# A change to a kernel

A Trainium2 kernel in raw Bass. Each change is traced through the code before it is run; then its result is given, and at the end why.

## The kernel

This version passes the check below. Parts that the changes do not touch are left out, as marked.

~~~python
from contextlib import ExitStack
import concourse.bass as bass
from concourse import mybir
ALU = mybir.AluOpType
ACT = mybir.ActivationFunctionType
AX_X = mybir.AxisListType.X
F32 = mybir.dt.float32
BF16 = mybir.dt.bfloat16
I32 = mybir.dt.int32
P = 128
W_K = 12.0
EPS = 1e-12
LAYERS = 2
def ge(eng, sem, value):
    if isinstance(value, int) and value <= 0:
        return
    eng.wait_ge(sem, value)
def recommender_program(nc, items, inputs, alias, features, adj_row, adj_col, adj_val, emb,
                        w_1, w_2, glu1_w, glu1_b, glu2_w, out):
    B, L = items.shape
    N, D = emb.shape
    E = adj_row.shape[0]
    BT = B // P
    BUCKET = 256
    NB = -(-N // BUCKET)
    ROWS = NB * BUCKET
    COLS = E // P
    TAIL = E - COLS * P
    C = 8
    SG = 8
    GR = -(-(COLS + 1) // (C * SG))
    R = 4
    NK = -(-(SG * C * P + NB * (R - 1)) // (R * P))
    LC = NK * R
    ECOLS = (GR * SG + 2) * C
    T = 24
    NT = -(-((E + GR * NB * (R - 1) + NB * (P - 1)) // P) // T) * T
    NST = NT // T
    Q = 4
    FAR = float(2 ** 20)
    SR, PR = 8, 4
    assert NST % 2 == 0 and SG % Q == 0 and D == P and 0 < TAIL < P and T % SR == 0 and SR % PR == 0
    LOOP = 2 * min(NST // 2 - 1, L // 2, NB // 2)
    LG = 4
    NG = -(-L // LG)
    PART = -(-NB // NG)
    NS = -(-N // 512)
    REM = N - (NS - 1) * 512
    TW = -(-NT // 3)
    with ExitStack() as ctx:
        def sb(name, shape, dt=F32):
            return ctx.enter_context(nc.sbuf_tensor(name, shape, dt))
        def sem(name):
            return ctx.enter_context(nc.semaphore(name))
        slots = nc.dram_tensor("sorted_edges", [NT * P // R, 2 * R], F32).ap()
        table1 = nc.dram_tensor("table1", [ROWS, D], F32).ap()
        combined = nc.dram_tensor("combined", [ROWS, D], F32).ap()
        acc = sb("acc", [P, ROWS])
# ... lines 59 to 61 left out
        def carve(base, words, dt=F32):
            v = base[:, at[0]:at[0] + words]
            at[0] += words
            return v if dt == F32 else v.bitcast(dt)
# ... lines 66 to 99 left out
        nh1 = carve(big, L * P)
        xT = carve(big, 2 * LG * P).rearrange("p (s n) -> p s n", s=2)
        ysum = carve(big, 2 * LG * P).rearrange("p (s n) -> p s n", s=2)
        nh2 = carve(big, 2 * LG * P).rearrange("p (s n) -> p s n", s=2)
        hsum = carve(big, 4 * D).rearrange("p (s d) -> p s d", s=4)
        hrow = carve(big, D)
        hsT = carve(big, P)
        bias2 = carve(big, P)
        beta = carve(big, L)
        sess = carve(big, 4 * D).rearrange("p (s d) -> p s d", s=4)
        selT = carve(big, P)
        junk = carve(big, D)
        rown = carve(big, 8)
        assert at[0] <= ROWS
        seq = ring[:, :].rearrange("p (h l d) -> p h l d", h=2, l=L)
        stage = sb("stage", [P, 4 * 512 * 2])
        ostage = stage[:, :].rearrange("p (s n) -> p s n", s=4)
        gnr = sb("gnr", [P, 2, 2, D])
        ident = sb("ident", [P, P])
# ... lines 119 to 127 left out
        sqj = sb("sqj", [P, 2, D])
        tot = sb("tot", [P, NB])
        ginv2 = sb("ginv2", [P, 2 * NB])
# ... lines 131 to 171 left out
        ssq = sb("ssq", [P, 2 * NB])
        ginv = sb("ginv", [P, 2 * NB])
        w1a = sb("w1a", [D, D])
        w1b = sb("w1b", [D, D])
# ... lines 176 to 178 left out
        g1T = sb("g1T", [D, D])
        g2T = sb("g2T", [D, D])
        b1c = sb("b1c", [D, 1])
# ... lines 182 to 184 left out
        bank = [ctx.enter_context(nc.psum_tensor(f"bank{i}", [P, 512], F32)) for i in range(8)]
        def octv(b):
            return bank[b][:, 0:NB * C].rearrange("p (b t) -> p b t", t=C)
# ... lines 188 to 194 left out
        s_v = sem("s_v")
# ... lines 196 to 239 left out
        s_ssq = sem("s_ssq")
# ... lines 241 to 246 left out
        s_nrm = sem("s_nrm")
        s_gi = sem("s_gi")
# ... lines 249 to 252 left out
        s_sq = s_g[0:2 * NG]
        s_x = sem("s_x")
        s_xc = sem("s_xc")
        s_hs = sem("s_hs")
        s_hT = sem("s_hT")
        s_z = sem("s_z")
        s_th = sem("s_th")
        s_hsc = sem("s_hsc")
        s_p2 = sem("s_p2")
        s_b2 = sem("s_b2")
        s_y = sem("s_y")
        s_ya = sem("s_ya")
        s_sg = sem("s_sg")
        s_bt = sem("s_bt")
        s_bm = sem("s_bm")
        s_ss = sem("s_ss")
        s_sn = sem("s_sn")
        s_sT = sem("s_sT")
        s_sTc = sem("s_sTc")
        s_sc = sem("s_sc")
        s_sca = sem("s_sca")
        s_scv = sem("s_scv")
        s_out = [sem(f"s_out{i}") for i in range(4)]
        block = ctx.enter_context(nc.Block())
        GRP = 7
# ... lines 278 to 285 left out
        def _(sp):
            sp.wait_ge(s_init, 3)
            for n, (dst, src) in enumerate(((e_row, adj_row), (e_col, adj_col), (e_val, adj_val))):
                sp.dma_start(dst[:, 0:COLS], src[0:COLS * P].rearrange("(p t) -> p t", t=COLS)).then_inc(s_edge, 16)
                sp.dma_start(dst[0:TAIL, COLS:COLS + 1],
                             src[COLS * P:E].rearrange("(p t) -> p t", t=1)).then_inc(s_edge, 16)
            sp.wait_ge(s_cst, 1)
            sp.dma_start(slots.rearrange("(p x) w -> p (x w)", p=P), acc[:, 0:NT * 2]).then_inc(s_zero, 16)
            sp.wait_ge(s_free, GR + 2)
            lines = slots.rearrange("(j x) w -> j (x w)", x=P // R)
            full = NT // P
            sp.dma_start(big[:, 0:full * 2 * P].rearrange("p (m w) -> p m w", m=full),
                         lines[0:full * P, :].rearrange("(m p) w -> p m w", p=P)).then_inc(s_meta, 16)
            sp.dma_start(big[0:NT - full * P, full * 2 * P:(full + 1) * 2 * P], lines[full * P:NT, :]
                         ).then_inc(s_meta, 16)
            for r in range(NB // GRP):
                sp.wait_ge(s_t1a, (GRP * (r + 1) + 1) // 2)
                sp.wait_ge(s_t1v, (GRP * (r + 1)) // 2)
                a, b = 2 * GRP * r, 2 * GRP * (r + 1)
                sp.dma_start(tab[0][:, a:b, :], big_rows[:, a:b, :]).then_inc(s_t1w, 16)
            sp.wait_ge(s_t1w, 16 * (NB // GRP))
            sp.dma_start(big_rows[:, 0:emb_full, :],
                         emb[0:emb_full * P, :].rearrange("(g p) d -> p g d", p=P)).then_inc(s_eld, 16)
            sp.wait_ge(s_fz, 1)
            sp.dma_start(big_rows[0:emb_rest, emb_full, :], emb[emb_full * P:N, :]).then_inc(s_eld, 16)
            sp.wait_ge(s_ec, NB)
            sp.dma_start(big_rows[0:emb_rest, emb_full, :], features[emb_full * P:N, :]).then_inc(s_fld, 16)
            sp.dma_start(big_rows[:, 0:emb_full, :],
                         features[0:emb_full * P, :].rearrange("(g p) d -> p g d", p=P)).then_inc(s_fld, 16)
            for r in range(NB // GRP):
                sp.wait_ge(s_cmb, GRP * (r + 1))
                a, b = 2 * GRP * r, 2 * GRP * (r + 1)
                sp.dma_start(tab[1][:, a:b, :], ring_rows[:, a:b, :]).then_inc(s_cw, 16)
            for bt in range(BT):
                for q in range(-(-NS // 2)):
                    m = (-(-NS // 2)) * bt + q
                    sp.wait_ge(s_sca, m + 1)
                    if 2 * q + 1 < NS:
                        sp.wait_ge(s_scv, (NS // 2) * bt + q + 1)
                    a, b = 1024 * q, min(1024 * q + 1024, N)
                    sp.dma_start(out[bt * P:(bt + 1) * P, a:b], ostage[:, m % 4, 0:b - a]).then_inc(s_out[m % 4], 16)
            total = (-(-NS // 2)) * BT
            for i in range(4):
                sp.wait_ge(s_out[i], 16 * ((total - i + 3) // 4))
# ... lines 330 to 357 left out
            def opened(n, waits):
                pool.wait_ge(s_gate, n + 1)
                for s, v in waits:
                    ge(pool, s, v)
                pool.tensor_tensor(gate[:, 0:1], gate[:, 1:2], gate[:, 1:2], ALU.add).then_inc(s_gate, 1)
# ... lines 363 to 373 left out
            def gather_step(layer, source, c, h):
                opened(GR + NST * layer + c, [(s_mr, NST * layer + c + 1)] +
                       ([(s_mm, NT * layer + T * (c - 1))] if not (isinstance(c, int) and c < 2) else []))
                for u in range(T):
                    s = h * T + u
                    pool.indirect_dma_start(msg[:, s, :], None, source,
                                            bass.IndirectOffsetOnAxis(cring[:, s:s + 1], 0)).then_inc(s_g[s], 16)
# ... lines 381 to 399 left out
        def _(act):
# ... lines 401 to 410 left out
            act.copy(g1T[:, :], bank[5][:, 0:D]).then_inc(s_wTc, 1)
            act.copy(g2T[:, :], bank[5][:, D:2 * D]).then_inc(s_wTc, 1)
            act.copy(eT[:, :], bank[5][:, 2 * D:2 * D + L]).then_inc(s_wTc, 1)
            act.wait_ge(s_pos, 1)
            act.copy(posb[:, :], bank[6][:, 0:L]).then_inc(s_posc, 1)
            def evacuate():
                act.copy(moved[:, :, :].rearrange("p c w -> p w c"),
                         bank[4][:, 0:2 * LC].rearrange("p (w c) -> p w c", w=2)).then_inc(s_gev, 1)
# ... lines 419 to 437 left out
            for m in range(-(-NT // P)):
                w = min(P, NT - P * m)
                act.wait_ge(s_mtr, m + 1)
                act.copy(m_val[:, m * P:m * P + w], bank[2 + m % 2][:, 0:w]).then_inc(s_mta, 1)
            for g in range(0, NB, 2):
                act.wait_ge(s_t1, g + 1)
                act.copy(big[:, 2 * D * g:2 * D * (g + 1)], bank[5][:, 0:2 * D]).then_inc(s_t1a, 1)
            act.wait_ge(s_eld, 32)
            def emb_rows(c, h):
                act.wait_ge(s_eT, c + 1)
                act.copy(idle[:, h:h + 1], ones[:, 0:1])
                act.copy(gnr[:, h, :, :], big_rows[:, bass.ds(2 * c, 2), :]).then_inc(s_ec, 1)
            with act.Fori(0, LOOP // 2) as i:
                for h in range(2):
# ... lines 452 to 454 left out
            for g in range(NB):
                act.wait_ge(s_t2, g + 1)
                act.copy(acc[:, 2 * D * g:2 * D * (g + 1)], bank[5 + g % 2][:, 0:2 * D]).then_inc(s_g2r, 1)
            act.wait_ge(s_g2r, NB)
            for g in range(NB):
                for q in range(2):
                    ge(act, s_ssq, 2 * g + q - 1)
                    act.activation(sqj[:, q, :], acc[:, (2 * g + q) * D:(2 * g + q + 1) * D], ACT.Square,
                                   scale=1.0 / (LAYERS + 1), accum_out=ssq[:, 2 * g + q:2 * g + q + 1]).then_inc(s_ssq, 1)
            act.wait_ge(s_ssq, 2 * NB)
            act.activation(ginv[:, :], ssq[:, :], ACT.Sqrt).then_inc(s_nrm, 1)
            def normalise(k):
                if k == 0:
                    act.wait_ge(s_gi, 3)
                for g in range(PART * k, min(NB, PART * (k + 1))):
                    ge(act, s_gnT, g - 1)
                    for q in range(2):
                        last = act.activation(gnr[:, g % 2, q, :], acc[:, (2 * g + q) * D:(2 * g + q + 1) * D], ACT.Copy,
                                              scale=ginv2[:, 2 * g + q:2 * g + q + 1])
                    last.then_inc(s_gn, 1)
            def tanh_step(bt, k):
                m, w = NG * bt + k, min(LG, L - LG * k)
                act.wait_ge(s_z, m + 1)
                ge(act, s_y, NG * (bt - 1) + k + 1)
                for j in range(w):
                    l = LG * k + j
                    last = act.activation(nh1[:, l * P:(l + 1) * P], bank[2 + m % 2][:, j * P:(j + 1) * P],
                                          ACT.Tanh, bias=posb[:, L - 1 - l:L - l])
                last.then_inc(s_th, 1)
            def read_in(bt, k):
                if bt == BT:
                    return
                m, w = NG * bt + k, min(LG, L - LG * k)
                if k < NG:
                    act.wait_ge(s_x, m + 1)
                    ge(act, s_z, m - 1)
                    act.copy(xT[:, m % 2, 0:w * P], bank[m % 2][:, 0:w * P]).then_inc(s_xc, 1)
                if k:
                    tanh_step(bt, k - 1)
            for k in range(NG + 1):
                read_in(0, k)
                normalise(k)
            for bt in range(BT):
                act.wait_ge(s_hT, bt + 1)
                act.copy(hsT[:, :], bank[4][:, P:2 * P]).then_inc(s_hsc, 1)
                for k in range(NG):
                    m, w = NG * bt + k, min(LG, L - LG * k)
                    act.wait_ge(s_ya, m + 1)
                    ge(act, s_bt, m - 1)
                    act.activation(nh2[:, m % 2, 0:w * P], ysum[:, m % 2, 0:w * P], ACT.Sigmoid).then_inc(s_sg, 1)
                    if k % 4 == 3:
                        read_in(bt + 1, k // 4)
                act.wait_ge(s_sn, 5 * bt + 1)
                act.activation(rown[:, 1:2], rown[:, 0:1], ACT.Sqrt).then_inc(s_sn, 1)
                for n in range(NS):
                    if n % 2:
                        if NG // 4 + n // 2 <= NG:
                            read_in(bt + 1, NG // 4 + n // 2)
                        continue
                    m = (-(-NS // 2)) * bt + n // 2
                    w = 512 if n < NS - 1 else REM
                    act.wait_ge(s_sc, NS * bt + n + 1)
                    ge(act, s_out[m % 4], 16 * (m // 4))
                    act.copy(ostage[:, m % 4, 0:w], bank[5][:, 0:w]).then_inc(s_sca, 1)
        @block.vector
        def _(dve):
# ... lines 521 to 528 left out
            def link(ins):
                chain[0] += 1
                ins.then_inc(s_v, 1)
                dve.wait_ge(s_v, chain[0])
            dve.wait_ge(s_edge, 96)
            dve.wait_ge(s_init, 5)
# ... lines 535 to 538 left out
            with dve.Fori(0, GR) as g:
# ... lines 540 to 544 left out
                dve.wait_ge(s_h, SG * (g + 1) + Q)
                dve.tensor_copy(gcnt[:, bass.ds(g, 1), :], bank[4][:, 0:NB].unsqueeze(1)).then_inc(s_red, 1)
            dve.wait_ge(s_red, GR + 1)
            link(dve.tensor_scalar(gpad_i[:, :, :], gcnt[:, :, :], float(R - 1), None, ALU.add))
# ... lines 549 to 585 left out
            def build(n, h):
                dve.tensor_tensor(oh[:, h, :, :], iota_bc[:, :, :],
                                  bkt[:, bass.ds(n * C, C)].unsqueeze(1).broadcast_to([P, NB, C]),
                                  ALU.is_equal).then_inc(s_oh, 1)
            def hot_columns(n, r):
                dve.wait_ge(s_val, C * n + 1)
                dve.tensor_tensor(hot_c[:, r, :, :], iota_c[:, :, :],
                                  place_c[:, r % 2, :].unsqueeze(1).broadcast_to([P, LC, C]), ALU.is_equal).then_inc(s_hc, 1)
            def hot_partitions(n, r, part):
                t = slice(part * C // 2, (part + 1) * C // 2)
                if part == 0:
                    dve.wait_ge(s_pm, n + 1)
                dve.tensor_tensor(at_p[:, r, t, :], iota_p[:, :].unsqueeze(1).broadcast_to([P, C // 2, P]),
                                  place_p[:, r % 2, t].unsqueeze(2).broadcast_to([P, C // 2, P]),
                                  ALU.is_equal).then_inc(s_hp, 1)
# ... lines 601 to 626 left out
            def targets(g, part):
                if part == 0:
                    dve.tensor_copy(dsnow[:, :], dscol[:, bass.ds(g, 1)])
                    dve.tensor_scalar(begun[0:NB + 1, :], block_at[0:NB + 1, :], lscol[:, bass.ds(g, 1)], None,
                                      ALU.is_ge).then_inc(s_bg, 1)
                else:
                    dve.wait_ge(s_dst, g + 1)
                    dve.wait_ge(s_free, g + 2)
                    dve.tensor_tensor(block_to[:, :], bank[7][:, 0:NK], block_id[:, :], ALU.add).then_inc(s_to, 1)
# ... lines 636 to 664 left out
            def fetch(c, h, layer):
                dve.tensor_copy(mlo[:, h * T:(h + 1) * T], m_lo[:, bass.ds(c * T, T)])
                dve.tensor_copy(mval[:, h * T:(h + 1) * T], m_val[:, bass.ds(c * T, T)])
                dve.tensor_copy(cring[:, h * T:(h + 1) * T], m_col[:, bass.ds(c * T, T)]).then_inc(s_mr, 1)
            def one_hot(u):
                dve.tensor_scalar(onehot[:, u % SR, :], iota_r[:, :], mlo[:, u:u + 1], mval[:, u:u + 1],
                                  ALU.is_equal, ALU.mult).then_inc(s_S, 1)
            def session_inputs():
                dve.wait_ge(s_sess, 48)
                dve.tensor_copy(al_f[:, :, :], al_i[:, :, :])
                link(dve.tensor_copy(it_f[:, :, :], it_i[:, :, :]))
                link(dve.tensor_scalar(it_n[:, :, :], it_f[:, :, :], 0.0, float(N), ALU.is_lt, ALU.mult))
                link(dve.tensor_tensor(it_f[:, :, :], it_f[:, :, :], it_n[:, :, :], ALU.add))
                link(dve.tensor_scalar(it_n[:, :, :], it_f[:, :, :], 0.0, float(N - 1), ALU.max, ALU.min))
                link(dve.tensor_scalar(mask[:, :, :], in_i[:, :, :], 0.0, None, ALU.not_equal))
                link(dve.tensor_reduce(mcnt[:, :], mask[:, :, :], AX_X, ALU.add))
                link(dve.reciprocal(mrec[:, :], mcnt[:, :]))
                for bt in range(BT):
                    link(dve.tensor_scalar(maskn[:, bt, :], mask[:, bt, :], mrec[:, bt:bt + 1], None, ALU.mult))
            def session_rows(l, v):
                dve.wait_ge(s_v, v + l)
                for bt in range(BT):
                    last = dve.scalar_tensor_tensor(junkl[:, bt, :], iota_l[:, :], al_f[:, bt, bass.ds(l, 1)],
                                                    it_n[:, bt, :], ALU.is_equal, ALU.mult,
                                                    accum_out=sidf[:, bass.ds(l, 1), bt])
                last.then_inc(s_v, 1)
            def add_embeddings(c, h):
                dve.wait_ge(s_eT, c + 3)
                dve.wait_ge(s_acc, NT + T * (c + 1) + 1)
                dve.tensor_tensor(acc[:, bass.ds(2 * D * c, 2 * D)], acc[:, bass.ds(2 * D * c, 2 * D)],
                                  bank[5 + h][:, 0:2 * D], ALU.add).then_inc(s_ea, 1)
            def round_step(layer, c, h, last=False):
                if not last:
                    fetch(c + 1, 1 - h, layer)
                for u in range(T):
                    j = NT * layer + T * c + u
                    dve.wait_ge(s_mm, j + 1)
                    if not last or u + SR < T:
                        if u + SR == T:
                            dve.wait_ge(s_mr, NST * layer + c + 2)
                        one_hot((h * T + u + SR) % (2 * T))
                    off = dve.value_load(tile_off[0:1, bass.ds(T * c + u, 1)], min_val=0, max_val=ROWS - BUCKET)
                    dve.wait_ge(s_acc, j + 1)
                    if layer and u == 0:
                        dve.wait_ge(s_ea, c + 2 if not isinstance(c, int) else min(c, NB) + 2)
                    dve.tensor_tensor(acc[:, bass.ds(off, BUCKET)], acc[:, bass.ds(off, BUCKET)],
                                      bank[u % PR][:, 0:BUCKET], ALU.add).then_inc(s_acc, 1)
                if layer == 0 and not (isinstance(c, int) and c >= L):
                    session_rows(c, v1)
# ... lines 714 to 717 left out
            for layer in range(LAYERS):
                if layer:
                    dve.wait_ge(s_mm, NT)
                fetch(0, 0, layer)
                dve.wait_ge(s_mr, NST * layer + 1)
                for u in range(SR):
                    one_hot(u)
# ... lines 725 to 734 left out
                if layer == 0:
                    chain[0] += L
                    dve.wait_ge(s_v, chain[0])
                    dve.tensor_copy(sidi[:, :, :], sidf[:, :, :]).then_inc(s_sid, 1)
                    for g in range(1, NB, 2):
# ... lines 740 to 743 left out
            dve.wait_ge(s_fld, 32)
            dve.wait_ge(s_mm, LAYERS * NT)
            for g in range(NB):
                cols = slice(2 * D * g, 2 * D * (g + 1))
                dve.wait_ge(s_g2r, g + 1)
                dve.scalar_tensor_tensor(ring[:, cols], acc[:, cols], 1.0 / (LAYERS + 1), big[:, cols],
                                         ALU.mult, ALU.add).then_inc(s_cmb, 1)
            dve.wait_ge(s_nrm, 1)
            dve.tensor_scalar(ginv[:, :], ginv[:, :], EPS, None, ALU.max).then_inc(s_gi, 1)
            dve.wait_ge(s_gi, 1)
            dve.reciprocal(ginv[:, :], ginv[:, :]).then_inc(s_gi, 1)
            dve.wait_ge(s_gi, 2)
            dve.tensor_scalar(ginv2[:, :], ginv[:, :], 1.0 / (LAYERS + 1), None, ALU.mult).then_inc(s_gi, 1)
            def operand(k):
                for g in range(PART * k, min(NB, PART * (k + 1))):
                    dve.wait_ge(s_gnT, g + 1)
                    dve.tensor_copy(acc[:, 2 * D * g:2 * D * (g + 1)], bank[5 + g % 2][:, 0:2 * D]).then_inc(s_gnc, 1)
            dve.wait_ge(s_cw, 16 * (NB // GRP))
            def read_in(bt, k):
                if bt == BT or k == NG:
                    return
                dve.wait_ge(s_sq[bt % 2 * NG + k], 16 * (NST + min(LG, L - LG * k) * (bt // 2 + 1)))
                dve.wait_ge(s_v, chain[0])
                for l in range(LG * k, min(L, LG * k + LG)):
                    if l >= 2:
                        dve.wait_ge(s_v, h_at[l - 2])
                        last = dve.scalar_tensor_tensor(hsum[:, l % 4, :], seq[:, bt % 2, l, :],
                                                        maskn[:, bt, l:l + 1], hsum[:, (l - 2) % 4, :],
                                                        ALU.mult, ALU.add)
                    else:
                        last = dve.tensor_scalar(hsum[:, l, :], seq[:, bt % 2, l, :], maskn[:, bt, l:l + 1],
                                                 None, ALU.mult)
                    last.then_inc(s_v, 1)
                    chain[0] += 1
                    h_at[l] = chain[0]
                if k == NG - 1:
                    dve.wait_ge(s_v, chain[0])
                    if bt:
                        dve.wait_ge(s_hT, bt)
                    dve.tensor_tensor(hrow[:, :], hsum[:, (L - 1) % 4, :], hsum[:, (L - 2) % 4, :],
                                      ALU.add).then_inc(s_hs, 1)
            def weigh(bt, k):
                m, w = NG * bt + k, min(LG, L - LG * k)
                dve.wait_ge(s_bt, m + 1)
                dve.tensor_tensor(beta[:, LG * k:LG * k + w], bank[(4, 7)[m % 2]][:, 0:w],
                                  mask[:, bt, LG * k:LG * k + w], ALU.mult).then_inc(s_bm, 1)
                dve.wait_ge(s_bm, m + 1)
                for l in range(LG * k, LG * k + w):
                    if l >= 2:
                        dve.wait_ge(s_v, e_at[l - 2])
                        last = dve.scalar_tensor_tensor(sess[:, l % 4, :], seq[:, bt % 2, l, :], beta[:, l:l + 1],
                                                        sess[:, (l - 2) % 4, :], ALU.mult, ALU.add)
                    else:
                        last = dve.tensor_scalar(sess[:, l, :], seq[:, bt % 2, l, :], beta[:, l:l + 1], None, ALU.mult)
                    last.then_inc(s_v, 1)
                    chain[0] += 1
                    e_at[l] = chain[0]
            h_at, e_at = {}, {}
            for k in range(NG):
                read_in(0, k)
                operand(k)
            for bt in range(BT):
                dve.wait_ge(s_p2, bt + 1)
                dve.tensor_scalar(bias2[:, :], bank[7][:, P:2 * P], b1c[:, 0:1], None, ALU.add).then_inc(s_b2, 1)
                dve.wait_ge(s_b2, bt + 1)
                for k in range(NG):
                    m, w = NG * bt + k, min(LG, L - LG * k)
                    dve.wait_ge(s_y, m + 1)
                    ge(dve, s_sg, m - 1)
                    dve.tensor_tensor(ysum[:, m % 2, 0:w * P].rearrange("p (l n) -> p l n", n=P),
                                      bank[5 + m % 2][:, 0:w * P].rearrange("p (l n) -> p l n", n=P),
                                      bias2[:, :].unsqueeze(1).broadcast_to([P, w, P]), ALU.add).then_inc(s_ya, 1)
                    if k:
                        weigh(bt, k - 1)
                    if k % 4 == 3:
                        read_in(bt + 1, k // 4)
                weigh(bt, NG - 1)
                dve.wait_ge(s_v, chain[0])
                dve.tensor_tensor(junk[:, :], sess[:, (L - 1) % 4, :], sess[:, (L - 2) % 4, :], ALU.add).then_inc(s_ss, 1)
                dve.wait_ge(s_ss, bt + 1)
                dve.tensor_tensor_reduce(sess[:, 0, :], junk[:, :], junk[:, :], 1.0, 0.0, ALU.mult, ALU.add,
                                         rown[:, 0:1]).then_inc(s_sn, 1)
                dve.wait_ge(s_sn, 5 * bt + 2)
                dve.tensor_scalar(rown[:, 2:3], rown[:, 1:2], EPS, None, ALU.max).then_inc(s_sn, 1)
                dve.wait_ge(s_sn, 5 * bt + 3)
                dve.reciprocal(rown[:, 3:4], rown[:, 2:3]).then_inc(s_sn, 1)
                dve.wait_ge(s_sn, 5 * bt + 4)
                dve.tensor_scalar(sess[:, 1, :], junk[:, :], rown[:, 3:4], W_K, ALU.mult, ALU.mult).then_inc(s_sn, 1)
                dve.wait_ge(s_sT, bt + 1)
                dve.tensor_copy(selT[:, :], bank[4][:, 2 * P:3 * P]).then_inc(s_sTc, 1)
                for n in range(1, NS, 2):
                    m = (-(-NS // 2)) * bt + n // 2
                    dve.wait_ge(s_sc, NS * bt + n + 1)
                    ge(dve, s_out[m % 4], 16 * (m // 4))
                    dve.tensor_copy(ostage[:, m % 4, 512:1024], bank[6][:, :]).then_inc(s_scv, 1)
                    if NG // 4 + n // 2 <= NG:
                        read_in(bt + 1, NG // 4 + n // 2)
        @block.tensor
        def _(pe):
            pe.wait_ge(s_wts, 112)
            pe.wait_ge(s_cst, 14)
            pe.transpose(bank[5][:, 0:D], g1[:, :], ident[:, :]).then_inc(s_wT, 1)
            pe.transpose(bank[5][:, D:2 * D], g2[:, :], ident[:, :]).then_inc(s_wT, 1)
            pe.transpose(bank[5][:, 2 * D:2 * D + L], erow[:, :], ident[0:L, 0:L]).then_inc(s_wT, 1)
            pe.wait_ge(s_wTc, 3)
            pe.matmul(bank[6][:, 0:L], w1a[:, :], eT[:, :], start=True, stop=True).then_inc(s_pos, 1)
            pe.wait_ge(s_posc, 1)
            pe.sem_inc(s_h, Q)
# ... lines 852 to 885 left out
            def permute(n, s):
                r = (s - 2) % Q
                for t in range(C):
                    if t % (C // 2) == 0:
                        pe.wait_ge(s_hp, 2 * n + t // (C // 2) + 1)
                    pe.wait_ge(s_val, C * (n + 2) + t + 2)
                    last = pe.matmul(bank[4][:, 0:2 * LC], at_p[:, r, t, :],
                                     at_c[:, r, t, :, :].rearrange("p w c -> p (w c)"),
                                     start=(s == 2 and t == 0), stop=(s == 1 and t == C - 1),
                                     skip_group_check=True)
                last.then_inc(s_pm, 1)
# ... lines 897 to 925 left out
            def transpose_embeddings(c, h):
                pe.wait_ge(s_ec, c + 1)
                pe.wait_ge(s_ea, c + 1)
                for q in range(2):
                    last = pe.transpose(bank[5 + h][:, q * D:(q + 1) * D], gnr[:, h, q, :], ident[:, :])
                last.then_inc(s_eT, 1)
            def products(layer, c, it, h):
                for u in range(T):
                    j = NT * layer + T * c + u
                    pe.wait_ge(s_g[h * T + u], 16 * ((NST // 2) * layer + it + 1))
                    pe.wait_ge(s_S, j + 1)
                    ge(pe, s_acc, j + 2 - PR)
                    pe.matmul(bank[u % PR][:, 0:BUCKET], msg[:, h * T + u, :], onehot[:, u % SR, :],
                              start=True, stop=True).then_inc(s_mm, 1)
            for layer in range(LAYERS):
                if layer == 1:
# ... lines 942 to 958 left out
                for g in range(NB):
# ... lines 960 to 966 left out
                    last.then_inc((s_t1, s_t2)[layer], 1)
            def operand(k):
                for g in range(PART * k, min(NB, PART * (k + 1))):
                    pe.wait_ge(s_gn, g + 1)
                    if g < 2:
                        pe.wait_ge(s_g2r, NB)
                    ge(pe, s_gnc, g - 1)
                    for q in range(2):
                        last = pe.transpose(bank[5 + g % 2][:, q * D:(q + 1) * D], gnr[:, g % 2, q, :], ident[:, :])
                    last.then_inc(s_gnT, 1)
            def first_product(bt, k):
                m, w = NG * bt + k, min(LG, L - LG * k)
                pe.wait_ge(s_xc, m + 1)
                ge(pe, s_th, m - 1)
                pe.matmul(bank[2 + m % 2][:, 0:w * P], w1b[:, :], xT[:, m % 2, 0:w * P],
                          start=True, stop=True).then_inc(s_z, 1)
            def read_in(bt, k):
                if bt == BT:
                    return
                m, w = NG * bt + k, min(LG, L - LG * k)
                if k < NG:
                    pe.wait_ge(s_sq[bt % 2 * NG + k], 16 * (NST + w * (bt // 2 + 1)))
                    ge(pe, s_xc, m - 1)
                    for j in range(w):
                        last = pe.transpose(bank[m % 2][:, j * P:(j + 1) * P], seq[:, bt % 2, LG * k + j, :],
                                            ident[:, :])
                    last.then_inc(s_x, 1)
                if k:
                    first_product(bt, k - 1)
            def read_out(bt, k):
                m, w = NG * bt + k, min(LG, L - LG * k)
                pe.wait_ge(s_sg, m + 1)
                ge(pe, s_bm, m - 1)
                for j in range(w):
                    last = pe.matmul(bank[(4, 7)[m % 2]][:, j:j + 1], nh2[:, m % 2, j * P:(j + 1) * P], w2c[:, :],
                                     start=True, stop=True)
                last.then_inc(s_bt, 1)
            for k in range(NG + 1):
                read_in(0, k)
                operand(k)
            for bt in range(BT):
                pe.wait_ge(s_hs, bt + 1)
                if bt:
                    pe.wait_ge(s_sTc, bt)
                pe.transpose(bank[4][:, P:2 * P], hrow[:, :], ident[:, :]).then_inc(s_hT, 1)
                pe.wait_ge(s_hsc, bt + 1)
                pe.matmul(bank[7][:, P:2 * P], g2T[:, :], hsT[:, :], start=True, stop=True).then_inc(s_p2, 1)
                for k in range(NG):
                    m, w = NG * bt + k, min(LG, L - LG * k)
                    pe.wait_ge(s_th, m + 1)
                    if k < 2:
                        pe.wait_ge(s_gnc, NB)
                        ge(pe, s_sca, (-(-NS // 2)) * bt)
                        ge(pe, s_scv, (NS // 2) * bt)
                    else:
                        pe.wait_ge(s_ya, m - 1)
                    pe.matmul(bank[5 + m % 2][:, 0:w * P], g1T[:, :], nh1[:, k * LG * P:(k * LG + w) * P],
                              start=True, stop=True).then_inc(s_y, 1)
                    if k:
                        if k == 1:
                            pe.wait_ge(s_b2, bt + 1)
                        read_out(bt, k - 1)
                    if k % 4 == 3:
                        read_in(bt + 1, k // 4)
                read_out(bt, NG - 1)
                pe.wait_ge(s_bm, NG * (bt + 1))
                pe.wait_ge(s_sn, 5 * (bt + 1))
                pe.transpose(bank[4][:, 2 * P:3 * P], sess[:, 1, :], ident[:, :]).then_inc(s_sT, 1)
                pe.wait_ge(s_sTc, bt + 1)
                for n in range(NS):
                    w = 512 if n < NS - 1 else REM
                    if n < 2:
                        pe.wait_ge(s_ya, NG * (bt + 1))
                    elif n % 2:
                        pe.wait_ge(s_scv, (NS // 2) * bt + n // 2)
                    else:
                        pe.wait_ge(s_sca, (-(-NS // 2)) * bt + n // 2)
                    pe.matmul(bank[5 + n % 2][:, 0:w], selT[:, :], acc[:, 512 * n:512 * n + w],
                              start=True, stop=True).then_inc(s_sc, 1)
                    if n % 2 and NG // 4 + n // 2 <= NG:
                        read_in(bt + 1, NG // 4 + n // 2)
_INS = ["r_items", "r_inputs", "r_alias_inputs", "L0_rec_item_features", "L0_rec_adj_row", "L0_rec_adj_col",
        "L0_rec_adj_val", "L0_rec_emb", "L0_rec_w_1", "L0_rec_w_2", "L0_rec_glu1_w", "L0_rec_glu1_b", "L0_rec_glu2_w"]
def kernel(**inputs):
    import numpy as _np
    import concourse.bacc as _bacc
    from concourse import mybir as _mybir
    from concourse.bass_utils import run_bass_kernel_spmd as _run
    nc = _bacc.Bacc("TRN2", target_bir_lowering=False, num_devices=1)
    arrays, args = {}, []
    for name in _INS:
        a = _np.ascontiguousarray(inputs[name])
        arrays[f"in_{name}"] = a
        args.append(nc.dram_tensor(f"in_{name}", a.shape, _mybir.dt.from_np(a.dtype), kind="ExternalInput").ap())
    shape = (inputs["r_items"].shape[0], inputs["L0_rec_emb"].shape[0])
    args.append(nc.dram_tensor("scores", shape, _mybir.dt.float32, kind="ExternalOutput").ap())
    recommender_program(nc, *args)
    r = _run(nc, [arrays], core_ids=[0])
    return r.results[0]["scores"]
~~~

## The check

Each version is built for the chip and then run in the instruction-level simulator with its race detector on. The run must end, and the outputs must be finite and agree with the reference within bounds. A version can fail by a data race, a semaphore race, a deadlock, NaN or inf, wrong values, a read of memory that it has not written, or a refusal by the build. The simulator fills memory that was never written with NaN and refuses most reads of bytes that still belong to an earlier tile.

## Change 1, to the kernel above

~~~diff
--- before.py
+++ after.py
@@ -46,6 +46,7 @@
     PART = -(-NB // NG)
     NS = -(-N // 512)
     REM = N - (NS - 1) * 512
+    assert PART * NG >= NB and 2 * NG >= NS
     TW = -(-NT // 3)
     with ExitStack() as ctx:
         def sb(name, shape, dt=F32):
@@ -456,13 +457,13 @@
                 act.wait_ge(s_t2, g + 1)
                 act.copy(acc[:, 2 * D * g:2 * D * (g + 1)], bank[5 + g % 2][:, 0:2 * D]).then_inc(s_g2r, 1)
             act.wait_ge(s_g2r, NB)
-            for g in range(NB):
-                for q in range(2):
-                    ge(act, s_ssq, 2 * g + q - 1)
-                    act.activation(sqj[:, q, :], acc[:, (2 * g + q) * D:(2 * g + q + 1) * D], ACT.Square,
-                                   scale=1.0 / (LAYERS + 1), accum_out=ssq[:, 2 * g + q:2 * g + q + 1]).then_inc(s_ssq, 1)
-            act.wait_ge(s_ssq, 2 * NB)
-            act.activation(ginv[:, :], ssq[:, :], ACT.Sqrt).then_inc(s_nrm, 1)
+            def squares(k):
+                for g in range(PART * k, min(NB, PART * (k + 1))):
+                    for q in range(2):
+                        ge(act, s_ssq, 2 * g + q - 1)
+                        act.activation(sqj[:, q, :], acc[:, (2 * g + q) * D:(2 * g + q + 1) * D], ACT.Square,
+                                       scale=1.0 / (LAYERS + 1), accum_out=ssq[:, 2 * g + q:2 * g + q + 1]
+                                       ).then_inc(s_ssq, 1)
             def normalise(k):
                 if k == 0:
                     act.wait_ge(s_gi, 3)
@@ -478,44 +479,44 @@
                 ge(act, s_y, NG * (bt - 1) + k + 1)
                 for j in range(w):
                     l = LG * k + j
-                    last = act.activation(nh1[:, l * P:(l + 1) * P], bank[2 + m % 2][:, j * P:(j + 1) * P],
+                    last = act.activation(nh1[:, l * P:(l + 1) * P], bank[1][:, j * P:(j + 1) * P],
                                           ACT.Tanh, bias=posb[:, L - 1 - l:L - l])
                 last.then_inc(s_th, 1)
             def read_in(bt, k):
-                if bt == BT:
+                if bt >= BT:
                     return
                 m, w = NG * bt + k, min(LG, L - LG * k)
                 if k < NG:
                     act.wait_ge(s_x, m + 1)
                     ge(act, s_z, m - 1)
-                    act.copy(xT[:, m % 2, 0:w * P], bank[m % 2][:, 0:w * P]).then_inc(s_xc, 1)
+                    act.copy(xT[:, m % 2, 0:w * P], bank[0][:, 0:w * P]).then_inc(s_xc, 1)
                 if k:
                     tanh_step(bt, k - 1)
             for k in range(NG + 1):
                 read_in(0, k)
-                normalise(k)
-            for bt in range(BT):
-                act.wait_ge(s_hT, bt + 1)
-                act.copy(hsT[:, :], bank[4][:, P:2 * P]).then_inc(s_hsc, 1)
+                squares(k)
+            act.wait_ge(s_ssq, 2 * NB)
+            act.activation(ginv[:, :], ssq[:, :], ACT.Sqrt).then_inc(s_nrm, 1)
+            for w in range(BT + 1):
                 for k in range(NG):
-                    m, w = NG * bt + k, min(LG, L - LG * k)
-                    act.wait_ge(s_ya, m + 1)
-                    ge(act, s_bt, m - 1)
-                    act.activation(nh2[:, m % 2, 0:w * P], ysum[:, m % 2, 0:w * P], ACT.Sigmoid).then_inc(s_sg, 1)
-                    if k % 4 == 3:
-                        read_in(bt + 1, k // 4)
-                act.wait_ge(s_sn, 5 * bt + 1)
-                act.activation(rown[:, 1:2], rown[:, 0:1], ACT.Sqrt).then_inc(s_sn, 1)
-                for n in range(NS):
-                    if n % 2:
-                        if NG // 4 + n // 2 <= NG:
-                            read_in(bt + 1, NG // 4 + n // 2)
-                        continue
-                    m = (-(-NS // 2)) * bt + n // 2
-                    w = 512 if n < NS - 1 else REM
-                    act.wait_ge(s_sc, NS * bt + n + 1)
-                    ge(act, s_out[m % 4], 16 * (m // 4))
-                    act.copy(ostage[:, m % 4, 0:w], bank[5][:, 0:w]).then_inc(s_sca, 1)
+                    if w < BT:
+                        m, n = NG * w + k, min(LG, L - LG * k) * P
+                        act.wait_ge(s_ya, m + 1)
+                        ge(act, s_bt, m - 1)
+                        act.activation(nh2[:, m % 2, 0:n], ysum[:, m % 2, 0:n], ACT.Sigmoid).then_inc(s_sg, 1)
+                    read_in(w + 1, k)
+                    if w == 0:
+                        normalise(k)
+                    elif 2 * k < NS:
+                        m = (-(-NS // 2)) * (w - 1) + k
+                        n = 512 if 2 * k < NS - 1 else REM
+                        act.wait_ge(s_sc, NS * (w - 1) + 2 * k + 1)
+                        ge(act, s_out[m % 4], 16 * (m // 4))
+                        act.copy(ostage[:, m % 4, 0:n], bank[5][:, 0:n]).then_inc(s_sca, 1)
+                read_in(w + 1, NG)
+                if w < BT:
+                    act.wait_ge(s_sn, 5 * w + 1)
+                    act.activation(rown[:, 1:2], rown[:, 0:1], ACT.Sqrt).then_inc(s_sn, 1)
         @block.vector
         def _(dve):
             dve.memset(e_row[:, COLS:ECOLS], -1).then_inc(s_init, 1)
@@ -748,19 +749,13 @@
                 dve.wait_ge(s_g2r, g + 1)
                 dve.scalar_tensor_tensor(ring[:, cols], acc[:, cols], 1.0 / (LAYERS + 1), big[:, cols],
                                          ALU.mult, ALU.add).then_inc(s_cmb, 1)
-            dve.wait_ge(s_nrm, 1)
-            dve.tensor_scalar(ginv[:, :], ginv[:, :], EPS, None, ALU.max).then_inc(s_gi, 1)
-            dve.wait_ge(s_gi, 1)
-            dve.reciprocal(ginv[:, :], ginv[:, :]).then_inc(s_gi, 1)
-            dve.wait_ge(s_gi, 2)
-            dve.tensor_scalar(ginv2[:, :], ginv[:, :], 1.0 / (LAYERS + 1), None, ALU.mult).then_inc(s_gi, 1)
             def operand(k):
                 for g in range(PART * k, min(NB, PART * (k + 1))):
                     dve.wait_ge(s_gnT, g + 1)
                     dve.tensor_copy(acc[:, 2 * D * g:2 * D * (g + 1)], bank[5 + g % 2][:, 0:2 * D]).then_inc(s_gnc, 1)
             dve.wait_ge(s_cw, 16 * (NB // GRP))
             def read_in(bt, k):
-                if bt == BT or k == NG:
+                if bt >= BT or k == NG:
                     return
                 dve.wait_ge(s_sq[bt % 2 * NG + k], 16 * (NST + min(LG, L - LG * k) * (bt // 2 + 1)))
                 dve.wait_ge(s_v, chain[0])
@@ -801,43 +796,53 @@
             h_at, e_at = {}, {}
             for k in range(NG):
                 read_in(0, k)
-                operand(k)
-            for bt in range(BT):
-                dve.wait_ge(s_p2, bt + 1)
-                dve.tensor_scalar(bias2[:, :], bank[7][:, P:2 * P], b1c[:, 0:1], None, ALU.add).then_inc(s_b2, 1)
-                dve.wait_ge(s_b2, bt + 1)
+            dve.wait_ge(s_nrm, 1)
+            dve.tensor_scalar(ginv[:, :], ginv[:, :], EPS, None, ALU.max).then_inc(s_gi, 1)
+            dve.wait_ge(s_gi, 1)
+            dve.reciprocal(ginv[:, :], ginv[:, :]).then_inc(s_gi, 1)
+            dve.wait_ge(s_gi, 2)
+            dve.tensor_scalar(ginv2[:, :], ginv[:, :], 1.0 / (LAYERS + 1), None, ALU.mult).then_inc(s_gi, 1)
+            for w in range(BT + 1):
+                if w < BT:
+                    dve.wait_ge(s_hT, w + 1)
+                    dve.tensor_copy(hsT[:, :], bank[4][:, P:2 * P]).then_inc(s_hsc, 1)
+                    dve.wait_ge(s_p2, w + 1)
+                    dve.tensor_scalar(bias2[:, :], bank[7][:, P:2 * P], b1c[:, 0:1], None, ALU.add).then_inc(s_b2, 1)
+                    dve.wait_ge(s_b2, w + 1)
                 for k in range(NG):
-                    m, w = NG * bt + k, min(LG, L - LG * k)
-                    dve.wait_ge(s_y, m + 1)
-                    ge(dve, s_sg, m - 1)
-                    dve.tensor_tensor(ysum[:, m % 2, 0:w * P].rearrange("p (l n) -> p l n", n=P),
-                                      bank[5 + m % 2][:, 0:w * P].rearrange("p (l n) -> p l n", n=P),
-                                      bias2[:, :].unsqueeze(1).broadcast_to([P, w, P]), ALU.add).then_inc(s_ya, 1)
-                    if k:
-                        weigh(bt, k - 1)
-                    if k % 4 == 3:
-                        read_in(bt + 1, k // 4)
-                weigh(bt, NG - 1)
-                dve.wait_ge(s_v, chain[0])
-                dve.tensor_tensor(junk[:, :], sess[:, (L - 1) % 4, :], sess[:, (L - 2) % 4, :], ALU.add).then_inc(s_ss, 1)
-                dve.wait_ge(s_ss, bt + 1)
-                dve.tensor_tensor_reduce(sess[:, 0, :], junk[:, :], junk[:, :], 1.0, 0.0, ALU.mult, ALU.add,
-                                         rown[:, 0:1]).then_inc(s_sn, 1)
-                dve.wait_ge(s_sn, 5 * bt + 2)
-                dve.tensor_scalar(rown[:, 2:3], rown[:, 1:2], EPS, None, ALU.max).then_inc(s_sn, 1)
-                dve.wait_ge(s_sn, 5 * bt + 3)
-                dve.reciprocal(rown[:, 3:4], rown[:, 2:3]).then_inc(s_sn, 1)
-                dve.wait_ge(s_sn, 5 * bt + 4)
-                dve.tensor_scalar(sess[:, 1, :], junk[:, :], rown[:, 3:4], W_K, ALU.mult, ALU.mult).then_inc(s_sn, 1)
-                dve.wait_ge(s_sT, bt + 1)
-                dve.tensor_copy(selT[:, :], bank[4][:, 2 * P:3 * P]).then_inc(s_sTc, 1)
-                for n in range(1, NS, 2):
-                    m = (-(-NS // 2)) * bt + n // 2
-                    dve.wait_ge(s_sc, NS * bt + n + 1)
-                    ge(dve, s_out[m % 4], 16 * (m // 4))
-                    dve.tensor_copy(ostage[:, m % 4, 512:1024], bank[6][:, :]).then_inc(s_scv, 1)
-                    if NG // 4 + n // 2 <= NG:
-                        read_in(bt + 1, NG // 4 + n // 2)
+                    if w < BT:
+                        m, n = NG * w + k, min(LG, L - LG * k)
+                        dve.wait_ge(s_y, m + 1)
+                        ge(dve, s_sg, m - 1)
+                        dve.tensor_tensor(ysum[:, m % 2, 0:n * P].rearrange("p (l n) -> p l n", n=P),
+                                          bank[2 + m % 2][:, 0:n * P].rearrange("p (l n) -> p l n", n=P),
+                                          bias2[:, :].unsqueeze(1).broadcast_to([P, n, P]), ALU.add).then_inc(s_ya, 1)
+                    if w and k == 0:
+                        dve.wait_ge(s_sT, w)
+                        dve.tensor_copy(selT[:, :], bank[4][:, 2 * P:3 * P]).then_inc(s_sTc, 1)
+                    if w < BT and k:
+                        weigh(w, k - 1)
+                    read_in(w + 1, k)
+                    if w == 0:
+                        operand(k)
+                    elif 2 * k + 1 < NS:
+                        m = (-(-NS // 2)) * (w - 1) + k
+                        dve.wait_ge(s_sc, NS * (w - 1) + 2 * k + 2)
+                        ge(dve, s_out[m % 4], 16 * (m // 4))
+                        dve.tensor_copy(ostage[:, m % 4, 512:1024], bank[6][:, :]).then_inc(s_scv, 1)
+                if w < BT:
+                    weigh(w, NG - 1)
+                    dve.wait_ge(s_v, chain[0])
+                    dve.tensor_tensor(junk[:, :], sess[:, (L - 1) % 4, :], sess[:, (L - 2) % 4, :], ALU.add).then_inc(s_ss, 1)
+                    dve.wait_ge(s_ss, w + 1)
+                    dve.tensor_tensor_reduce(sess[:, 0, :], junk[:, :], junk[:, :], 1.0, 0.0, ALU.mult, ALU.add,
+                                             rown[:, 0:1]).then_inc(s_sn, 1)
+                    dve.wait_ge(s_sn, 5 * w + 2)
+                    dve.tensor_scalar(rown[:, 2:3], rown[:, 1:2], EPS, None, ALU.max).then_inc(s_sn, 1)
+                    dve.wait_ge(s_sn, 5 * w + 3)
+                    dve.reciprocal(rown[:, 3:4], rown[:, 2:3]).then_inc(s_sn, 1)
+                    dve.wait_ge(s_sn, 5 * w + 4)
+                    dve.tensor_scalar(sess[:, 1, :], junk[:, :], rown[:, 3:4], W_K, ALU.mult, ALU.mult).then_inc(s_sn, 1)
         @block.tensor
         def _(pe):
             pe.wait_ge(s_wts, 112)
@@ -977,22 +982,17 @@
             def first_product(bt, k):
                 m, w = NG * bt + k, min(LG, L - LG * k)
                 pe.wait_ge(s_xc, m + 1)
-                ge(pe, s_th, m - 1)
-                pe.matmul(bank[2 + m % 2][:, 0:w * P], w1b[:, :], xT[:, m % 2, 0:w * P],
-                          start=True, stop=True).then_inc(s_z, 1)
-            def read_in(bt, k):
-                if bt == BT:
+                ge(pe, s_th, m)
+                pe.matmul(bank[1][:, 0:w * P], w1b[:, :], xT[:, m % 2, 0:w * P], start=True, stop=True).then_inc(s_z, 1)
+            def rows_in(bt, k):
+                if bt >= BT:
                     return
                 m, w = NG * bt + k, min(LG, L - LG * k)
-                if k < NG:
-                    pe.wait_ge(s_sq[bt % 2 * NG + k], 16 * (NST + w * (bt // 2 + 1)))
-                    ge(pe, s_xc, m - 1)
-                    for j in range(w):
-                        last = pe.transpose(bank[m % 2][:, j * P:(j + 1) * P], seq[:, bt % 2, LG * k + j, :],
-                                            ident[:, :])
-                    last.then_inc(s_x, 1)
-                if k:
-                    first_product(bt, k - 1)
+                pe.wait_ge(s_sq[bt % 2 * NG + k], 16 * (NST + w * (bt // 2 + 1)))
+                ge(pe, s_xc, m)
+                for j in range(w):
+                    last = pe.transpose(bank[0][:, j * P:(j + 1) * P], seq[:, bt % 2, LG * k + j, :], ident[:, :])
+                last.then_inc(s_x, 1)
             def read_out(bt, k):
                 m, w = NG * bt + k, min(LG, L - LG * k)
                 pe.wait_ge(s_sg, m + 1)
@@ -1001,50 +1001,52 @@
                     last = pe.matmul(bank[(4, 7)[m % 2]][:, j:j + 1], nh2[:, m % 2, j * P:(j + 1) * P], w2c[:, :],
                                      start=True, stop=True)
                 last.then_inc(s_bt, 1)
-            for k in range(NG + 1):
-                read_in(0, k)
-                operand(k)
-            for bt in range(BT):
-                pe.wait_ge(s_hs, bt + 1)
-                if bt:
-                    pe.wait_ge(s_sTc, bt)
-                pe.transpose(bank[4][:, P:2 * P], hrow[:, :], ident[:, :]).then_inc(s_hT, 1)
-                pe.wait_ge(s_hsc, bt + 1)
-                pe.matmul(bank[7][:, P:2 * P], g2T[:, :], hsT[:, :], start=True, stop=True).then_inc(s_p2, 1)
+            def scores(bt, n):
+                if bt < 0 or n >= NS:
+                    return
+                w = 512 if n < NS - 1 else REM
+                if n % 2:
+                    ge(pe, s_scv, (NS // 2) * bt + n // 2)
+                else:
+                    ge(pe, s_sca, (-(-NS // 2)) * bt + n // 2)
+                pe.matmul(bank[5 + n % 2][:, 0:w], selT[:, :], acc[:, 512 * n:512 * n + w],
+                          start=True, stop=True).then_inc(s_sc, 1)
+            for k in range(NG):
+                rows_in(0, k)
+                if k:
+                    first_product(0, k - 1)
+            first_product(0, NG - 1)
+            for w in range(BT + 1):
+                if w < BT:
+                    pe.wait_ge(s_hs, w + 1)
+                    pe.transpose(bank[4][:, P:2 * P], hrow[:, :], ident[:, :]).then_inc(s_hT, 1)
+                    pe.wait_ge(s_hsc, w + 1)
+                    pe.matmul(bank[7][:, P:2 * P], g2T[:, :], hsT[:, :], start=True, stop=True).then_inc(s_p2, 1)
                 for k in range(NG):
-                    m, w = NG * bt + k, min(LG, L - LG * k)
-                    pe.wait_ge(s_th, m + 1)
-                    if k < 2:
+                    if w < BT:
+                        m, n = NG * w + k, min(LG, L - LG * k) * P
+                        if k:
+                            read_out(w, k - 1)
+                        pe.wait_ge(s_th, m + 1)
+                        ge(pe, s_ya, m - 1)
+                        pe.matmul(bank[2 + m % 2][:, 0:n], g1T[:, :], nh1[:, k * LG * P:k * LG * P + n],
+                                  start=True, stop=True).then_inc(s_y, 1)
+                    rows_in(w + 1, k)
+                    if w and k == 0:
+                        pe.wait_ge(s_sn, 5 * w)
+                        pe.transpose(bank[4][:, 2 * P:3 * P], sess[:, 1, :], ident[:, :]).then_inc(s_sT, 1)
+                        pe.wait_ge(s_sTc, w)
                         pe.wait_ge(s_gnc, NB)
-                        ge(pe, s_sca, (-(-NS // 2)) * bt)
-                        ge(pe, s_scv, (NS // 2) * bt)
-                    else:
-                        pe.wait_ge(s_ya, m - 1)
-                    pe.matmul(bank[5 + m % 2][:, 0:w * P], g1T[:, :], nh1[:, k * LG * P:(k * LG + w) * P],
-                              start=True, stop=True).then_inc(s_y, 1)
-                    if k:
-                        if k == 1:
-                            pe.wait_ge(s_b2, bt + 1)
-                        read_out(bt, k - 1)
-                    if k % 4 == 3:
-                        read_in(bt + 1, k // 4)
-                read_out(bt, NG - 1)
-                pe.wait_ge(s_bm, NG * (bt + 1))
-                pe.wait_ge(s_sn, 5 * (bt + 1))
-                pe.transpose(bank[4][:, 2 * P:3 * P], sess[:, 1, :], ident[:, :]).then_inc(s_sT, 1)
-                pe.wait_ge(s_sTc, bt + 1)
-                for n in range(NS):
-                    w = 512 if n < NS - 1 else REM
-                    if n < 2:
-                        pe.wait_ge(s_ya, NG * (bt + 1))
-                    elif n % 2:
-                        pe.wait_ge(s_scv, (NS // 2) * bt + n // 2)
-                    else:
-                        pe.wait_ge(s_sca, (-(-NS // 2)) * bt + n // 2)
-                    pe.matmul(bank[5 + n % 2][:, 0:w], selT[:, :], acc[:, 512 * n:512 * n + w],
-                              start=True, stop=True).then_inc(s_sc, 1)
-                    if n % 2 and NG // 4 + n // 2 <= NG:
-                        read_in(bt + 1, NG // 4 + n // 2)
+                    scores(w - 1, 2 * k)
+                    if k and w + 1 < BT:
+                        first_product(w + 1, k - 1)
+                    if w == 0:
+                        operand(k)
+                    scores(w - 1, 2 * k + 1)
+                if w + 1 < BT:
+                    first_product(w + 1, NG - 1)
+                if w < BT:
+                    read_out(w, NG - 1)
 _INS = ["r_items", "r_inputs", "r_alias_inputs", "L0_rec_item_features", "L0_rec_adj_row", "L0_rec_adj_col",
         "L0_rec_adj_val", "L0_rec_emb", "L0_rec_w_1", "L0_rec_w_2", "L0_rec_glu1_w", "L0_rec_glu1_b", "L0_rec_glu2_w"]
 def kernel(**inputs):
~~~

### Trace

1. Diff in order.
 - New assert on `PART`, `NG`, `NS`.
 - ACT: squares become `squares(k)` after `read_in(0, k)`; tanh reads bank 1, the xT copy reads bank 0; the `hsT` copy leaves ACT; windows `w` in 0..BT mix sigmoid, `read_in(w+1, k)`, `normalise` and score copies.
 - DVE: the `ginv` chain moves after `read_in(0, *)`; DVE now copies `hsT`; `ysum` reads banks 2/3; `selT` and odd score copies move one window later.
 - PE: banks 0 and 1 single-buffered, `y` in banks 2/3, `scores` delayed one window, `read_out(w, NG-1)` last in its window. The waits `pe.wait_ge(s_bm, NG * (bt + 1))`, s_b2, and `s_sTc` before the hT transpose are gone.

2. Sizes. `assert at[0] <= ROWS` with the carves gives 129L + 4744 <= 256·NB. `ring` holds 2·L·d words through `seq`, and it is addressed to 2·D·NB, so with d = D, L >= NB. The grouped writes `range(NB // GRP)` with GRP = 7 must cover all NB, so NB is a multiple of 7. NB = 35 would need L <= 32 and L >= 35, which fails. NB = 42 leaves L 42..46 and NB = 49 leaves L 49..60. The value L = 50 fits: NG = 13, PART = 4, 11194 <= 12544. DVE copies full 512 columns for odd n; NS = 25 fits the new assert, 26 >= 25. L itself is not printed; NG = 13 is the working value.

3. Bank 0: does single buffering race? `rows_in` has `ge(pe, s_xc, m)`. For m = 0 there is no wait, for m = 1 it needs one xT copy, for m = 13 thirteen. ACT increments s_xc on the copy that read bank 0. Ordered. xT slot m % 2 is rewritten only after `ge(act, s_z, m - 1)`, the matmul of m - 2. Ordered.

4. Bank 1: `first_product` waits `ge(pe, s_th, m)`, so tanh of m - 1 has finished reading. `nh1` is overwritten by tanh(bt, k) only after `s_y` reaches NG*(bt-1)+k+1, the matmul that read that slice. Closed.

5. Banks 2/3: `ge(pe, s_ya, m - 1)` means the add of m - 2 has read the same bank. For k = 0 of window 1, m = 13, s_ya >= 12 covers m = 11 in bank 3. Closed.

6. Banks 5/6: in window 0 only `operand` uses them. Window 1 has `pe.wait_ge(s_gnc, NB)` before `scores(0, 0)`. scores(0, 2) waits s_sca 1, scores(0, 3) waits s_scv 1, and scores(0, 24) waits s_sca 12. In bt = 1, scores(1, 0) waits s_sca 13 and scores(1, 1) waits s_scv 12, the totals of bt 0. Ordered.

7. `hsT` on DVE: written after s_hT w+1; the earlier reader, the s_p2 matmul of window w - 1, was waited by DVE itself. bias2 follows s_p2. The removed s_b2 wait: read_out(w, 0) waits s_sg, which waits s_ya, whose add follows `dve.wait_ge(s_b2, w + 1)`. Covered through the chain.

8. `selT` and `sess`: DVE rewrites selT after `s_sT` w. PE issues that transpose after every score of w - 2, and matmuls complete in program order. weigh(w, 0), which overwrites sess slot 1 at l = 1, comes at k = 1, after the s_sT wait. Closed.

9. Deadlock? Window 0, k = 0: PE y(0) after tanh; DVE adds; ACT sigmoid; PE rows_in(1, 0); ACT copies xT; normalise(0) waits s_gi 3, which DVE posts before its windows, from s_nrm, which ACT posts before its own. k = 6: read_out(0, 5) needs s_sg 6 and s_bm 4, and weigh(0, 3) ran on DVE in iteration 4. k = 12: read_out(0, 11), y(12), rows_in(1, 12), first_product(1, 11). End: first_product(1, 12) needs s_xc 26 and s_th 25; ACT's `read_in(1, NG)` then gets s_z 26. Then s_sn 1 comes from DVE after read_out(0, 12). Window 1, k = 0: s_sn 5 is posted by DVE at the end of its window 0, before it needs s_hT 2 further on. No cycle in the printed lines; the pool's refill waits are left out.

10. Bank 4 and 7: the column blocks of read_out are 0:w in `bank[(4, 7)[m % 2]]`, hT is bank 4 P:2P, p2 is bank 7 P:2P, sT is bank 4 2P:3P. The list of removed waits holds `pe.wait_ge(s_bm, NG * (bt + 1))`, which used to hold PE until every weigh of the batch had read its bank. Which wait replaces it?
 - sT in window w waits s_sn 5w, after weigh(w-1, NG-1) on DVE: covered.
 - p2 waits `s_hsc` w+1, posted by a DVE copy at the start of window w, after the last weigh: covered.
 - hT waits only `pe.wait_ge(s_hs, w + 1)`.

11. Who posts s_hs = 2? DVE `read_in(1, 12)` at `if k == NG - 1`, called in window 0 at k = 12, before `weigh(w, NG - 1)`. DVE order there: ysum(12), weigh(0, 11), read_in(1, 12) with s_hs 2, operand(12), then weigh(0, 12).
 PE order: read_out(0, 12) with m = 12, m % 2 = 0, into bank 4 columns 0:2, posting s_bt 13; then window 1: wait s_hs 2, `pe.transpose(bank[4][:, P:2 * P], hrow...)`. Its only other guard is read_out's `ge(pe, s_bm, m - 1)` = 11, two weighs short of 13.
 weigh(0, 12) waits s_bt 13 and reads `bank[(4, 7)[0]][:, 0:2]`, bank 4. The transpose writes bank 4, all 128 partitions, right behind the matmul that released the read. Nothing orders the two: the read needs s_bt 13, the write needs s_hs 2, and neither waits for s_bm 13.

12. Do disjoint columns save it? The Trainium skill's PSUM page says that a TensorE write and a VectorE access to one bank and quadrant at once collide even at disjoint columns, and that guards go by bank. They do not save it.
 If NG were even, m = NG - 1 would be odd, the last weigh would read bank 7, and weigh(0, NG - 2) precedes the s_hs post, so the case would close. With NG odd it opens at w = 1, provided BT >= 2, which the two halves of `seq` and `bt // 2` suggest.

13. Other moved reads: `squares` reads acc while DVE only reads it; `operand` writes acc after s_gnT, which follows normalise, which follows s_gi 3. The ginv chain keeps its waits. No NaN source appears.

14. Weighing: the only open place is the hT transpose into bank 4 in window 1 against the beta read of weigh(0, NG - 1). It is unordered whenever NG is odd, and on PE the two matmul-class instructions are adjacent, so overlap is likely too. The unseen L is the remaining doubt. The forecast is a PSUM bank conflict reported as a data race.

Verdict before the run: it fails with a data race (chance of passing: 14 in 100).

### Result

The version failed with a data race.

~~~text
PsumBankConflict: PSUM bank conflict (core 0): DVE READ(bank4) and the earlier PE WRITE(bank4) both use PSUM bank 4, partitions 0-31, and nothing orders them: the earlier instruction is PE instruction #8518 and engine DVE is only synchronized with PE instructions through #8517.
Prior Instruction I-15576 :  PE Matmult wait:S[s_hs]>=2 out=[dt.float32@bank4_set+128:[[512, 128], [1, 128]]] in=[dt.float32@ident_set:[[128, 128], [1, 128]], dt.float32@big_set+9984:[[12544, 128], [1, 128]]] start_tensor_calc=True stop_tensor_calc=True is_transpose=True tile_size=(128, 128) tile_position=(0, 0)  update:S[s_hT]++1
Current Instruction I-11149 : DVE TensorTensor wait:S[s_bt]>=13 out=[dt.float32@big_set+10416:[[12544, 128], [1, 2]]] in=[dt.float32@bank4_set:[[512, 128], [1, 2]], dt.float32@mask_set+48:[[200, 128], [1, 2]]] op=AluOpType.mult  update:S[s_bm]++1
~~~

## Trying a fix

Steps 10 to 12 found this: the PE write waiting `s_hs` >= 2 is window 1's `hrow` transpose, and the DVE read waiting `s_bt` >= 13 is `weigh(0, 12)` on bank 4. Dropping `pe.wait_ge(s_bm, NG * (bt + 1))` opened it; that count must precede the transpose.

~~~diff
--- before.py
+++ after.py
@@ -1020,4 +1020,5 @@
                 if w < BT:
                     pe.wait_ge(s_hs, w + 1)
+                    ge(pe, s_bm, NG * w)
                     pe.transpose(bank[4][:, P:2 * P], hrow[:, :], ident[:, :]).then_inc(s_hT, 1)
                     pe.wait_ge(s_hsc, w + 1)
~~~

All weighs of earlier windows now finish reading before the transpose writes bank 4. No cycle follows: the thirteenth `s_bm` needs only `s_bt` 13, which PE posts in `read_out(0, 12)` before it reaches this wait, and window 0 skips the wait. Sigmoid, tanh and score copies keep their counts. The remaining risk is a second fault hidden behind the first, chiefly in the Pool refill of `seq`, whose lines are left out. Chance of passing: 83 in 100.

The patched version passed the check.

The pass confirms the added order; the patched version was not run on a chip. It cures the fault and keeps all of the change. In window 2 the wait asks more than the transpose needs: the last weigh, m = 25, uses bank 7. "Dropping" the wait did not alone open it: the `s_sTc` wait before hT was dropped too, and `s_hs` and sT also moved. "needs only `s_bt` 13" is false: DVE first passes `operand(12)`, waiting `s_gnT`, which PE also posts before the new wait, so there is still no cycle. Posting `s_hs` after the last weigh would also do.

## Why change 1 failed

The rule is that two engines' accesses to one PSUM bank and 32-partition quadrant must be ordered, whatever the columns: here the write, on all four quadrants, must wait for the last read of the bank.

Several things protected these lines before the change. PE passed `pe.wait_ge(s_bm, NG * (bt + 1))` and then `pe.wait_ge(s_sn, 5 * (bt + 1))` before sT, and sT came before the next hT. PE then waited for `s_sTc`, before the scores and again before the next hT, and DVE posts it after `weigh(bt, NG - 1)`. DVE also reached `read_in(bt + 1, NG - 1)`, which posts `s_hs`, among the score copies, after `weigh(bt, NG - 1)`. The change dropped the `s_bm` wait and the `s_sTc` wait before hT, moved sT and the scores with their waits behind the next hT, and moved the `s_hs` post ahead of the last weigh, so none was left.

A chip could be harmed: the Trainium skill's PSUM page states that a TensorE write and a VectorE access to one bank and quadrant at once raise `PSUM_COLLISION`, even at disjoint columns, and readers mostly get wrong data. Whether the two overlap in time on a chip was not run.

The trace in hindsight. The forecast of the trace was right. Step 11 decided it, by listing the DVE order and finding `s_bm` guarded only to 11. Step 10 led there by listing the removed waits, though it names only the `s_bm` wait for an order that the `s_sn` and `s_sTc` waits and the later `s_hs` post also gave.

Step 14 is too narrow in calling window 1 the only open place: with BT = 4, the last weigh of window 2 has m = 38, again bank 4, so the transpose in window 3 is unordered in the same way, and `NG * w` covers it too.

Step 2's NG = 13 rested on unprinted sizes, with d = D assumed; the message's row of 12544 and offset 10416 confirm NB = 49 and L = 50. Step 12's doubt about BT >= 2 is settled by the mask row of 200.

Step 9 left the pool's refill waits open; the patched version ran to its end and passed, so they raised neither a deadlock nor a race in that run. Step 7's claim that the `s_b2` wait is covered through `s_sg` and `s_ya` holds in the code.

To carry over. When work is moved across iterations and a semaphore's increment now comes before the engine's last PSUM read of the old iteration, check, for each bank and quadrant that two engines use, whatever the columns, that something still orders the accesses which the removed waits and the old program order kept apart, also for the parity of the bank index at the last trip.
